# A change to a kernel

A Trainium2 kernel in raw Bass for eight cores. Each change is traced through the code before it is run; then its result is given, and at the end why.

## The inputs

From the reference program:

~~~python
kernel_name = 'mk_seq_preln_d1_jaxref_1024_888129'
def setup_inputs(seed: int = 0):
    np.random.seed(seed)
    _w = jnp.asarray
    def _L0_attn_setup():
        import jax, jax.numpy as jnp
        import numpy as np
        B, N, DIM = (2, 4096, 1024)
        H, DH, F = (16, 64, 256)
        key = jax.random.key(seed)
        ks = jax.random.split(key, 12)
        s = 1.0 / np.sqrt(DIM)
        inp = {'x': jax.random.normal(ks[0], (B, N, DIM), jnp.float32), 'Wq': jax.random.normal(ks[1], (DIM, H * DH), jnp.float32) * s, 'bq': jax.random.normal(ks[2], (H * DH,), jnp.float32) * 0.02, 'Wk': jax.random.normal(ks[3], (DIM, H * DH), jnp.float32) * s, 'bk': jax.random.normal(ks[4], (H * DH,), jnp.float32) * 0.02, 'Wv': jax.random.normal(ks[5], (DIM, H * DH), jnp.float32) * s, 'bv': jax.random.normal(ks[6], (H * DH,), jnp.float32) * 0.02, 'Wproj': jax.random.normal(ks[7], (H * DH, DIM), jnp.float32) * s, 'bproj': jax.random.normal(ks[8], (DIM,), jnp.float32) * 0.02, 'wq_feat': jax.random.normal(ks[9], (DH, F), jnp.float32) / np.sqrt(DH), 'wk_feat': jax.random.normal(ks[10], (DH, F), jnp.float32) / np.sqrt(DH)}
        return inp
    _L0_attn_in = _L0_attn_setup()
    def _L0_ffn_setup():
        import jax, jax.numpy as jnp
        import numpy as np
        D_MODEL = 1024
        D_FF = 4096
        NUM_EXPERTS = 8
        B, N = (16, 1024)
        key = jax.random.key(seed)
        ks = jax.random.split(key, 7)
        s_in = 1.0 / np.sqrt(D_MODEL)
        s_ff = 1.0 / np.sqrt(D_FF)
        return {'x': jax.random.normal(ks[0], (B, N, D_MODEL), dtype=jnp.float32), 'Wr': jax.random.uniform(ks[1], (D_MODEL, NUM_EXPERTS), jnp.float32, -s_in, s_in), 'br': jax.random.uniform(ks[2], (NUM_EXPERTS,), jnp.float32, -s_in, s_in), 'W1': jax.random.uniform(ks[3], (NUM_EXPERTS, D_MODEL, D_FF), jnp.float32, -s_in, s_in), 'b1': jax.random.uniform(ks[4], (NUM_EXPERTS, D_FF), jnp.float32, -s_in, s_in), 'W2': jax.random.uniform(ks[5], (NUM_EXPERTS, D_FF, D_MODEL), jnp.float32, -s_ff, s_ff), 'b2': jax.random.uniform(ks[6], (NUM_EXPERTS, D_MODEL), jnp.float32, -s_ff, s_ff)}
    _L0_ffn_in = _L0_ffn_setup()
    _d = {
        "L0_attn_x": _L0_attn_in["x"],
        "L0_attn_Wq": _L0_attn_in["Wq"],
        "L0_attn_bq": _L0_attn_in["bq"],
        "L0_attn_Wk": _L0_attn_in["Wk"],
        "L0_attn_bk": _L0_attn_in["bk"],
        "L0_attn_Wv": _L0_attn_in["Wv"],
        "L0_attn_bv": _L0_attn_in["bv"],
        "L0_attn_Wproj": _L0_attn_in["Wproj"],
        "L0_attn_bproj": _L0_attn_in["bproj"],
        "L0_attn_wq_feat": _L0_attn_in["wq_feat"],
        "L0_attn_wk_feat": _L0_attn_in["wk_feat"],
        "L0_ffn_Wr": _L0_ffn_in["Wr"],
        "L0_ffn_br": _L0_ffn_in["br"],
        "L0_ffn_W1": _L0_ffn_in["W1"],
        "L0_ffn_b1": _L0_ffn_in["b1"],
        "L0_ffn_W2": _L0_ffn_in["W2"],
        "L0_ffn_b2": _L0_ffn_in["b2"],
    }
    _x0 = _d["L0_attn_x"]
    _d["L0_attn_x"] = jax.random.normal(jax.random.fold_in(jax.random.key(seed), 1), (8, 8192, 1024), dtype=_x0.dtype)
    del _x0
    return _d
~~~

## The kernel

This version passes the check below.

~~~python
import contextlib
import numpy as np
import ml_dtypes
import concourse.bass as bass
import concourse.mybir as mybir
from concourse.bass_utils import run_bass_kernel_spmd
F32 = mybir.dt.float32
BF16 = mybir.dt.bfloat16
I32 = mybir.dt.int32
AF = mybir.ActivationFunctionType
ALU = mybir.AluOpType
AXX = mybir.AxisListType.X
N_CORES = 8
SEQ = 8192
D = 1024
H = 16
FD = 256
DFF = 4096
NEXP = 8
TG = 512
NG = SEQ // TG
NSUB = SEQ // 128
NU = 8 * NG
TC = 256
NCT = SEQ // TC
LAG_Q = 7
LAG_N = 2
LAG_P = 12
RING = 4
NSLOT = NU + LAG_P + 8
Y_ACT = range(52, 63)
KB = 1024
SMALL0 = 16512
MAIN0 = 20352
MAIN_END = MAIN0 + 204 * KB
W1_BLOCKS = [(0, 1), (1, 2), (2, 3), (3, 4), (4, 6), (6, 8),
             (8, 12), (12, 16), (16, 24), (24, 32)]
W2_BLOCKS = [(0, 8), (8, 18), (18, 25), (25, 32)]
TILES = [(0, 1), (2,)] + [(h, h + 1) for h in range(3, NCT - 1, 2)] + [(NCT - 1,)]
F1_ORDER = [(t, fc) for f0, f1e in W1_BLOCKS for t in range(2) for fc in range(f0, f1e)]
F1_ORDER += [(t, fc) for t in range(2, len(TILES)) for fc in range(32)]
F1_POS = {tf: i for i, tf in enumerate(F1_ORDER)}
F1_DONE = [max(F1_POS[(t, fc)] for fc in range(32)) + 1 for t in range(len(TILES))]
TILE_OF = {h: t for t, hs in enumerate(TILES) for h in hs}
def build_program():
    nc = bass.Bass("TRN2", target_bir_lowering=False)
    x_d = nc.dram_tensor("x", [SEQ, D], F32, kind="ExternalInput")
    wq_d = nc.dram_tensor("wq", [2, 128, 8, 512], F32, kind="ExternalInput")
    wk_d = nc.dram_tensor("wk", [2, 128, 8, 512], F32, kind="ExternalInput")
    wv_d = nc.dram_tensor("wv", [2, 128, 8, 512], F32, kind="ExternalInput")
    wp_d = nc.dram_tensor("wp", [2, 128, 8, 512], F32, kind="ExternalInput")
    bc_d = nc.dram_tensor("bcols", [128, 16], F32, kind="ExternalInput")
    bvr_d = nc.dram_tensor("bvrep", [128, D], F32, kind="ExternalInput")
    bpr_d = nc.dram_tensor("bprep", [128, D], F32, kind="ExternalInput")
    wqf_d = nc.dram_tensor("wqf", [128, FD], F32, kind="ExternalInput")
    wkf_d = nc.dram_tensor("wkf", [128, FD], F32, kind="ExternalInput")
    wr_d = nc.dram_tensor("wr", [128, 512], F32, kind="ExternalInput")
    rc_d = nc.dram_tensor("rconst", [128, 24], F32, kind="ExternalInput")
    w1_d = nc.dram_tensor("w1", [NEXP * 32, 128, D], F32, kind="ExternalInput")
    b1_d = nc.dram_tensor("b1", [NEXP * 32, 128], F32, kind="ExternalInput")
    w2_d = nc.dram_tensor("w2", [NEXP * DFF, D], F32, kind="ExternalInput")
    b2_d = nc.dram_tensor("b2", [NEXP * 32, 32], F32, kind="ExternalInput")
    eye_d = nc.dram_tensor("eyebf", [128, 128], BF16, kind="ExternalInput")
    out_d = nc.dram_tensor("out", [SEQ, D], F32, kind="ExternalOutput")
    x1_scr = nc.dram_tensor("x1scr", [SEQ, D], F32, kind="Internal")
    xn_scr = nc.dram_tensor("xnscr", [NG, 128, 8, TG], BF16, kind="Internal")
    y_scr = nc.dram_tensor("yscr", [SEQ, D], BF16, kind="Internal")
    ctx = contextlib.ExitStack()
    def at(name, shape, dt, off):
        return nc.alloc_sbuf_tensor_at(name, shape, dt, offset=off)
    small_at = [SMALL0]
    def small(name, shape, dt):
        n = 4 * int(np.prod(shape[1:]))
        t = at(name, shape, dt, small_at[0])
        small_at[0] += (n + 31) // 32 * 32
        assert small_at[0] <= MAIN0
        return t
    def main(name, shape, dt, kb):
        return at(name, shape, dt, MAIN0 + int(kb * KB))
    def sem(name):
        return ctx.enter_context(nc.semaphore(name))
    epscol = small("epscol", [128, 1], F32)
    seq128 = small("seq128", [128, 128], F32)
    part = small("part", [128, 1], F32)
    self32 = small("self32", [128, 136], F32)
    selb = small("selb", [128, 136], BF16)
    dsm = small("dsm", [128, 8], F32)
    rec = small("rec", [128, 8], F32)
    rc = small("rconst_s", [128, 24], F32)
    cand = small("cand", [128, 8], F32)
    smax = small("smax", [128, 1], F32)
    eseli = small("eseli", [128, 1], I32)
    b1selT = small("b1selT", [128, 32], F32)
    bcols = small("bcols_s", [128, 16], F32)
    bkc, bqc = bcols[:, 0:8], bcols[:, 8:16]
    warm = small("warm", [128, 1], F32)
    bst = small("bst", [128, 48], F32)
    mv = [small(f"mv{i}", [128, 8], F32) for i in range(2)]
    lnv = [small(f"lnv{i}", [128, 4], F32) for i in range(2)]
    rstd = [small(f"rstd{i}", [128, 4], F32) for i in range(2)]
    bsty = small("bsty", [128, 48], F32)
    mvy = small("mvy", [128, 8], F32)
    lnvy = small("lnvy", [128, 4], F32)
    rstdy = small("rstdy", [128, 4], F32)
    nmy = small("nmy", [128, 4], F32)
    nmry = small("nmry", [128, 4], F32)
    wk = main("wk_s", [128, 2, 8, 512], BF16, 0)
    wv = main("wv_s", [128, 2, 8, 512], BF16, 16)
    wq = main("wq_s", [128, 2, 8, 512], BF16, 32)
    wp = main("wp_s", [128, 2, 8, 512], BF16, 48)
    xnT = [main(f"xnT{i}", [128, 8, TG], BF16, 64 + 8 * i) for i in range(2)]
    kT = main("kT", [128, 8, TG], BF16, 80)
    v = [main(f"v{i}", [128, 4, H, 65], BF16, 88 + 8.125 * i) for i in range(2)]
    kp = [main(f"kp{i}", [128, 2, 1024], BF16, 104.25 + 4 * i) for i in range(2)]
    ctxacc = main("ctxacc", [128, 32, 65], F32, 112.25)
    xa = [main(f"xa{i}", [128, D], F32, 128.25 + 4 * i) for i in range(8)]
    xn = [main(f"xn{i}", [128, 4, D], BF16, 160.25 + 8 * i) for i in range(2)]
    bvrep = main("bvrep_s", [128, D], F32, 176.25)
    attk = [main(f"attk{i}", [128, 4, D], BF16, 8 * i) for i in range(2)]
    yacc = main("yacc", [128, D], F32, 122)
    attT = [main(f"attT{i}", [128, 8, TG], BF16, 16 + 8 * i) for i in range(2)]
    qT = main("qT", [128, 8, TG], BF16, 80)
    xb = [main(f"xb{i}", [128, D], F32, 88 + 4 * i) for i in range(8)]
    wr = main("wr_s", [128, 512], F32, 120)
    qp = [main(f"qp{i}", [128, 2048], BF16, 128.25 + 4 * i) for i in range(RING)]
    y = [main(f"y{i}", [128, D], BF16, 172.25 + 2 * i) for i in range(8)]
    b0 = 188.25
    eye = main("eye", [128, 128], BF16, b0)
    wqf = main("wqf_s", [128, FD], BF16, b0 + 0.25)
    wkf = main("wkf_s", [128, FD], BF16, b0 + 0.75)
    ctxT = main("ctxT", [128, 32, 65], BF16, b0 + 1.25)
    bprep = main("bprep_s", [128, D], F32, b0 + 7.25)
    dsb = main("dsb", [128, TG], F32, b0 + 11.25)
    w1 = main("w1_s", [128, 32, 8, 128], BF16, 0)
    yta = main("yta", [128, 8, 2 * TC], BF16, 64)
    ytb = main("ytb", [128, 8, TC], BF16, 72)
    x1c = [main(f"x1c{i}", [128, D], F32, 76 + 4 * i) for i in range(3)]
    b2rep = main("b2rep", [128, D], F32, 88)
    w2a = main("w2a", [128, 18, D], BF16, 92)
    w2b = main("w2b", [128, 14, D], BF16, 176)
    w2 = [w2a[:, i, :] for i in range(18)] + [w2b[:, i, :] for i in range(14)]
    hb = [main(f"hb{i}", [128, 32, TC], BF16, 128 + 16 * i) for i in range(3)]
    PF = [ctx.enter_context(nc.psum_tensor(f"pf{i}", [128, 1024], F32)) for i in range(2)]
    PK = ctx.enter_context(nc.psum_tensor("pk", [128, 512], F32))
    PV = ctx.enter_context(nc.psum_tensor("pv", [128, 512], F32))
    PN = ctx.enter_context(nc.psum_tensor("pn", [128, 1024], F32))
    PC, PT = PN[:, 0:512], PN[:, 512:1024]
    W_ALT = NU - LAG_P - LAG_Q + 1
    PTb = [b.bitcast(BF16) for b in (PT, PC, PF[1][:, 0:512], PF[1][:, 512:1024])]
    PNv = PN[:, :].rearrange("p (b c) -> p b c", c=512)[:, :, 0:260
                                                        ].rearrange("p b (k d) -> p b k d", d=65)
    PKV = [PK[:, :], PV[:, :]]
    P1 = [PF[0][:, 0:512], PF[0][:, 512:1024], PF[1][:, 0:512], PF[1][:, 512:1024]]
    P2 = [PK[:, :], PV[:, :], PC, PT]
    s_eye = sem("s_eye")
    s_bc = sem("s_bcols")
    s_bv = sem("s_bv")
    s_const = sem("s_const")
    s_wkf = sem("s_wkf")
    s_wqf = sem("s_wqf")
    s_wk = [sem(f"s_wk{i}") for i in range(2)]
    s_wv = [sem(f"s_wv{i}") for i in range(2)]
    s_wq = sem("s_wq")
    s_wp = sem("s_wp")
    s_ms = sem("s_memset")
    s_d = sem("s_dve_chain")
    s_xa = [sem(f"s_xa{i}") for i in range(8)]
    s_va = sem("s_va")
    s_ln = sem("s_ln")
    s_rstd = sem("s_rstd")
    s_aff = sem("s_aff")
    s_tp = sem("s_tp")
    s_tev = sem("s_tev")
    s_xtr = [sem(f"s_xtr{i}") for i in range(2)]
    s_xst = [sem(f"s_xst{i}") for i in range(2)]
    s_kmm = sem("s_kmm")
    s_kev = sem("s_kev")
    s_vmm = sem("s_vmm")
    s_vev = sem("s_vev")
    s_kf = sem("s_kf")
    s_kexp = sem("s_kexp")
    s_ctx = sem("s_ctx")
    s_cev = sem("s_cev")
    s_xnl = [sem(f"s_xnl{i}") for i in range(2)]
    s_qmm = sem("s_qmm")
    s_qev = sem("s_qev")
    s_qf = sem("s_qf")
    s_qexp = sem("s_qexp")
    s_n = sem("s_n")
    s_att = sem("s_att")
    s_atr = [sem(f"s_atr{i}") for i in range(4)]
    s_pr = sem("s_pr")
    s_xb = [sem(f"s_xb{i}") for i in range(8)]
    s_xbp = sem("s_xbp")
    s_x1 = sem("s_x1")
    s_x1st = [sem(f"s_x1st{i}") for i in range(8)]
    s_vy = sem("s_vy")
    s_rstdy = sem("s_rstdy")
    s_yd = sem("s_y_dve")
    s_ya = sem("s_y_act")
    s_nmr = sem("s_nmr")
    s_yacc = sem("s_yacc")
    s_ysm = sem("s_ysm")
    s_wr = sem("s_wr")
    s_yst = [sem(f"s_yst{i}") for i in range(8)]
    s_rdve = sem("s_router_dve")
    s_rpe = sem("s_router_pe")
    s_gb1 = sem("s_gb1")
    s_gb2 = sem("s_gb2")
    s_gw1 = [sem(f"s_gw1_{i}") for i in range(len(W1_BLOCKS))]
    s_gw2 = [sem(f"s_gw2_{i}") for i in range(4)]
    s_yta = sem("s_yta")
    s_ytb = sem("s_ytb")
    s_x1c = [sem(f"s_x1c{i}") for i in range(3)]
    s_f1 = sem("s_f1")
    s_hev = sem("s_hev")
    s_f2 = sem("s_f2")
    s_oc = sem("s_oc")
    s_ost = [sem(f"s_ost{i}") for i in range(3)]
    N_CONST = 2
    def p_bank(w):
        return PK[:, :] if w >= W_ALT and w % 2 == 1 else PV[:, :]
    def wait_y(eng, n):
        if n in Y_ACT:
            eng.wait_ge(s_ya, n - Y_ACT[0] + 1)
        elif n < Y_ACT[0]:
            eng.wait_ge(s_yd, n + 1)
        else:
            eng.wait_ge(s_yd, n + 1 - len(Y_ACT))
    def sp_prog(sp):
        def load_xa(n):
            if n >= 8:
                sp.wait_ge(s_aff, n - 7)
            sp.dma_start(out=xa[n % 8][:, :], in_=x_d[n * 128:(n + 1) * 128, :]
                         ).then_inc(s_xa[n % 8], 16)
        def load_xn(g):
            sp.wait_ge(s_xst[g % 2], 16 * (NG // 2))
            if g < 2:
                sp.wait_ge(s_vmm, 8 * (NG - 1 + g))
            else:
                sp.wait_ge(s_qmm, 8 * (g - 1))
            sp.dma_start(out=xnT[g % 2][:, :, :], in_=xn_scr[g]).then_inc(s_xnl[g % 2], 16)
        sp.dma_start(out=eye[:, :], in_=eye_d[:, :]).then_inc(s_eye, 16)
        for n in range(4):
            load_xa(n)
        sp.dma_start(out=bcols[:, :], in_=bc_d[:, :]).then_inc(s_bc, 16)
        sp.wait_ge(s_wk[0], 16)
        sp.dma_start(out=bvrep[:, :], in_=bvr_d[:, :]).then_inc(s_bv, 16)
        for n in range(4, 8):
            load_xa(n)
        sp.wait_ge(s_wv[1], 16)
        for n in range(8, 16):
            load_xa(n)
        sp.dma_start(out=bprep[:, :], in_=bpr_d[:, :]).then_inc(s_const, 16)
        sp.dma_start(out=rc[:, :], in_=rc_d[:, :]).then_inc(s_const, 16)
        for g in range(NG):
            if 4 <= g + 2 < NG:
                for s in range(4):
                    load_xa(4 * (g + 2) + s)
            if g < 2:
                sp.wait_ge(s_tev, 8 * (g + 1))
            else:
                for s in range(4):
                    sp.wait_ge(s_aff, 4 * g + s + 1)
                    if s == 0:
                        sp.wait_ge(s_kmm, 8 * (g - 1))
                        sp.wait_ge(s_vmm, 8 * (g - 1))
                        sp.wait_ge(s_xst[g % 2], 16 * (g // 2))
                    sp.dma_start_transpose(out=xnT[g % 2][:, :, s * 128:(s + 1) * 128],
                                           in_=xn[g % 2][:, s, :]).then_inc(s_xtr[g % 2], 16)
                sp.wait_ge(s_xtr[g % 2], 64 * (g // 2))
            sp.dma_start(out=xn_scr[g], in_=xnT[g % 2][:, :, :]).then_inc(s_xst[g % 2], 16)
        load_xn(0)
        load_xn(1)
        for u in range(NSLOT + 1):
            if u % 8 == 1 and 2 <= (u + 15) // 8 < NG:
                load_xn((u + 15) // 8)
            if u % 2 == 1 and 0 <= (u - LAG_P + 8) // 2 < NSUB:
                n = (u - LAG_P + 8) // 2
                if n < 8:
                    sp.wait_ge(s_cev, NU)
                    sp.wait_ge(s_qf, 2 * (u - 2))
                else:
                    wait_y(sp, n - 8)
                    sp.wait_ge(s_x1st[n % 8], 16 * (n // 8))
                sp.dma_start(out=xb[n % 8][:, :], in_=x_d[n * 128:(n + 1) * 128, :]
                             ).then_inc(s_xb[n % 8], 16)
            if u >= 10 and (u - 10) % 8 < 4 and (u - 10) // 8 < NG:
                g, s = (u - 10) // 8, (u - 10) % 8
                sp.wait_ge(s_att, 8 * (g + 1))
                if g >= 2:
                    sp.wait_ge(s_pr, 8 * (g - 1))
                sp.dma_start_transpose(out=attT[g % 2][:, :, s * 128:(s + 1) * 128],
                                       in_=attk[g % 2][:, s, :]).then_inc(s_atr[s], 16)
            if u % 2 == 0 and 0 <= (u - LAG_P - 2) // 2 < NSUB:
                n = (u - LAG_P - 2) // 2
                sp.wait_ge(s_x1, 2 * n + 2)
                sp.dma_start(out=x1_scr[n * 128:(n + 1) * 128, :], in_=xb[n % 8][:, :]
                             ).then_inc(s_x1st[n % 8], 16)
            w = u - LAG_P - 6
            if w >= 0 and w % 4 < 2 and w // 4 < NSUB // 2:
                n = 2 * (w // 4) + w % 4
                wait_y(sp, n)
                sp.dma_start(out=y_scr[n * 128:(n + 1) * 128, :], in_=y[n % 8][:, :]
                             ).then_inc(s_yst[n % 8], 16)
            if u == 3:
                sp.wait_ge(s_cev, NU)
                sp.dma_start(out=wr[:, :], in_=wr_d[:, :]).then_inc(s_wr, 16)
            if u in (NU - 9, NU - 8, NU - 1):
                t = (NU - 9, NU - 8, NU - 1).index(u)
                sp.wait_ge(s_qmm, NU if t == 2 else NU - 8)
                load_yt(sp, t, t)
        sp.wait_ge(s_gw1[5], 16)
        for n in range(3):
            load_x1(sp, n)
        for h in range(NCT):
            if h == 0:
                sp.wait_ge(s_f1, F1_DONE[1])
                load_yt(sp, 3, 0)
                load_yt(sp, 4, 1)
                load_yt(sp, NCT - 1, 2)
            elif h == 3 or (h % 2 == 0 and 4 <= h < NCT - 4):
                a = h + 3 - h % 2
                sp.wait_ge(s_f1, F1_DONE[TILE_OF[a] - 1])
                load_yt(sp, a, 0)
                load_yt(sp, a + 1, 1)
            for n in (2 * h, 2 * h + 1):
                sp.wait_ge(s_oc, 2 * n + 2)
                sp.dma_start(out=out_d[n * 128:(n + 1) * 128, :], in_=x1c[n % 3][:, :]
                             ).then_inc(s_ost[n % 3], 16)
                if n + 3 < NSUB:
                    sp.wait_ge(s_ost[n % 3], 16 * (n // 3 + 1))
                    load_x1(sp, n + 3)
        for i in range(3):
            sp.wait_ge(s_ost[i], 16 * len(range(i, NSUB, 3)))
    def load_yt(sp, h, i):
        for n in (2 * h, 2 * h + 1):
            sp.wait_ge(s_yst[n % 8], 16 * (n // 8 + 1))
        if i == 2:
            sp.dma_start_transpose(out=ytb[:, :, :], in_=y_scr[h * TC:(h + 1) * TC, :]
                                   ).then_inc(s_ytb, 16)
        else:
            sp.dma_start_transpose(out=yta[:, :, i * TC:(i + 1) * TC],
                                   in_=y_scr[h * TC:(h + 1) * TC, :]).then_inc(s_yta, 16)
    def load_x1(sp, n):
        sp.wait_ge(s_x1st[n % 8], 16 * (n // 8 + 1))
        sp.dma_start(out=x1c[n % 3][:, :], in_=x1_scr[n * 128:(n + 1) * 128, :]
                     ).then_inc(s_x1c[n % 3], 16)
    def act_prog(act):
        n_ln = [0]
        def rstd_of(s_var, n_var, var, ln, out, s_out):
            act.wait_ge(s_var, n_var)
            act.activation(ln, var, AF.Ln, bias=epscol[:, :], scale=1.0).then_inc(s_ln, 1)
            n_ln[0] += 1
            act.wait_ge(s_ln, n_ln[0])
            act.activation(out, ln, AF.Exp, bias=0.0, scale=-0.5).then_inc(s_out, 1)
        def rstd_0(s):
            rstd_of(s_va, s + 1, mv[0][:, 2 * s + 1:2 * s + 2], lnv[0][:, s:s + 1],
                    rstd[0][:, s:s + 1],
                    s_rstd)
        def rstd_a(g):
            rstd_of(s_va, 4 * (g + 1), mv[g % 2][:, 1:8:2], lnv[g % 2][:, 0:4],
                    rstd[g % 2][:, 0:4], s_rstd)
        def rstd_y(j):
            s = 2 * (j % 2)
            rstd_of(s_vy, 2 * (j + 1), mvy[:, 2 * s + 1:2 * s + 4:2], lnvy[:, s:s + 2],
                    rstdy[:, s:s + 2], s_rstdy)
        def rstd_y1(n):
            s = n % 4
            rstd_of(s_vy, n + 1, mvy[:, 2 * s + 1:2 * s + 2], lnvy[:, s:s + 1],
                    rstdy[:, s:s + 1], s_rstdy)
        def apply_y(n):
            s = n % 4
            c = 2 * (n - Y_ACT[0])
            act.activation(nmy[:, s:s + 1], mvy[:, 2 * s:2 * s + 1], AF.Copy, bias=0.0,
                           scale=-1.0).then_inc(s_nmr, 1)
            act.wait_ge(s_rstdy, n // 2 + 1 + n // (NSUB - 1))
            act.wait_ge(s_nmr, c + 1)
            act.activation(nmry[:, s:s + 1], nmy[:, s:s + 1], AF.Identity, bias=0.0,
                           scale=rstdy[:, s:s + 1]).then_inc(s_nmr, 1)
            act.wait_ge(s_nmr, c + 2)
            act.wait_ge(s_yacc, n - 7)
            act.wait_ge(s_yst[n % 8], 16 * (n // 8))
            act.activation(y[n % 8][:, :], xb[n % 8][:, :], AF.Identity,
                           bias=nmry[:, s:s + 1], scale=rstdy[:, s:s + 1]).then_inc(s_ya, 1)
        def t_ev(g, p):
            n, s, half = 8 * g + p, p // 2, p % 2
            act.wait_ge(s_tp, n + 1)
            act.activation(xnT[g][:, 4 * half:4 * half + 4, s * 128:(s + 1) * 128],
                           PTb[n % 4][:, 0:512].rearrange("p (c t) -> p c t", t=128),
                           AF.Copy).then_inc(s_tev, 1)
        def k_ev(g, p):
            act.wait_ge(s_kmm, 8 * g + p + 1)
            act.activation(kT[:, p, :], PKV[p % 2] if g == 0 else PK[:, :], AF.Identity, bias=bkc[:, p:p + 1], scale=1.0
                           ).then_inc(s_kev, 1)
        def k_exp(g, p):
            n = 8 * g + p
            for par in range(2):
                act.wait_ge(s_kf, 2 * n + par + 1)
                if par == 0 and n >= 2:
                    act.wait_ge(s_ctx, n - 1)
                act.activation(kp[p % 2][:, par, :], PF[par][:, :], AF.Exp).then_inc(s_kexp, 1)
        def q_ev(n):
            act.wait_ge(s_qmm, n + 1)
            act.activation(qT[:, n % 8, :], PK[:, :], AF.Identity,
                           bias=bqc[:, n % 8:n % 8 + 1], scale=1.0).then_inc(s_qev, 1)
        def q_exp(u, fc):
            act.wait_ge(s_qf, 2 * u + fc + 1)
            if fc == 0 and u >= RING:
                act.wait_ge(s_n, u - RING + 1)
            act.activation(qp[u % RING][:, fc * 1024:(fc + 1) * 1024], PF[fc][:, :], AF.Exp
                           ).then_inc(s_qexp, 1)
        act.wait_ge(s_ms, 1)
        act.activation(warm[:, :], epscol[:, :], AF.Ln, bias=epscol[:, :], scale=1.0)
        rstd_0(0)
        for s in range(1, 4):
            rstd_0(s)
            t_ev(0, 2 * s - 2)
            t_ev(0, 2 * s - 1)
        t_ev(0, 6)
        t_ev(0, 7)
        act.wait_ge(s_bc, 16)
        for p in range(8):
            k_ev(0, p)
        for s in range(4):
            rstd_of(s_va, 5 + s, mv[1][:, 2 * s + 1:2 * s + 2], lnv[1][:, s:s + 1],
                    rstd[1][:, s:s + 1], s_rstd)
        for p in range(8):
            t_ev(1, p)
        for g in range(NG):
            for p in range(8):
                if g == 0 and p == 1:
                    rstd_a(2)
                k_exp(g, p)
                if g + 1 < NG:
                    k_ev(g + 1, p)
                elif p >= 1:
                    if p == 1:
                        act.wait_ge(s_const, 16 * N_CONST)
                    q_ev(p - 1)
                if p == 4 and g + 3 < NG:
                    rstd_a(g + 3)
        for u in range(NSLOT + 1):
            if u + LAG_Q < NU:
                q_ev(u + LAG_Q)
            if u < NU:
                q_exp(u, 0)
                q_exp(u, 1)
            w = u - LAG_P - 4
            if w == NU - 4:
                rstd_y1(NSUB - 2)
                apply_y(NSUB - 2)
                rstd_y1(NSUB - 1)
            elif w >= 0 and w % 4 == 0 and w < NU:
                rstd_y(w // 4)
                for n in (w // 2, w // 2 + 1):
                    if n in Y_ACT:
                        apply_y(n)
        act.wait_ge(s_gb1, 16)
        for n, (t, fc) in enumerate(F1_ORDER):
            act.wait_ge(s_f1, n + 1)
            for i, h in enumerate(TILES[t]):
                i_h = act.activation(hb[h % 3][:, fc, :], P1[n % 4][:, i * TC:(i + 1) * TC],
                                     AF.Relu, bias=b1selT[:, fc:fc + 1], scale=1.0)
            i_h.then_inc(s_hev, 1)
    def dve_prog(dve):
        n_d = [0]
        def mark(ins):
            n_d[0] += 1
            ins.then_inc(s_d, 1)
            return n_d[0]
        def stats_a(g, s):
            n = 4 * g + s
            dve.wait_ge(s_xa[n % 8], 16 * (n // 8 + 1))
            b = 12 * s
            dve.bn_stats(bst[:, b:b + 6], xa[n % 8][:, 0:512])
            c = mark(dve.bn_stats(bst[:, b + 6:b + 12], xa[n % 8][:, 512:1024]))
            dve.wait_ge(s_d, c)
            dve.bn_aggr(mv[g % 2][:, 2 * s:2 * s + 2],
                        bst[:, b:b + 12].rearrange("p (a b) -> p a b", b=6)
                        ).then_inc(s_va, 1)
        def apply_a(g, s):
            n = 4 * g + s
            if g < 2:
                dve.wait_ge(s_rstd, 4 * g + s + 1)
            elif s == 0:
                dve.wait_ge(s_rstd, g + 7)
            if g in (2, 3):
                dve.wait_ge(s_tp, 8 * (g - 2) + 2 * s + 2)
            elif g >= 4 and s == 0:
                dve.wait_ge(s_xtr[g % 2], 64 * (g // 2 - 1))
            dve.tensor_scalar(xn[g % 2][:, s, :], xa[n % 8][:, :],
                              mv[g % 2][:, 2 * s:2 * s + 1], rstd[g % 2][:, s:s + 1], ALU.subtract, ALU.mult).then_inc(s_aff, 1)
        def c_acc(g, p):
            src = PC[:, 0:260].rearrange("p (a b) -> p a b", b=65)
            dst = ctxacc[:, 4 * p:4 * p + 4, :]
            dve.wait_ge(s_ctx, 8 * g + p + 1)
            if g == 0:
                dve.tensor_copy(dst, src).then_inc(s_cev, 1)
            else:
                dve.wait_ge(s_cev, 8 * (g - 1) + p + 1)
                if g < NG - 1:
                    dve.tensor_tensor(dst, src, dst, ALU.add).then_inc(s_cev, 1)
                else:
                    dve.tensor_tensor(ctxT[:, 4 * p:4 * p + 4, :], src, dst, ALU.add
                                      ).then_inc(s_cev, 1)
        def v_ev(g, p):
            s, half = p % 4, p // 4
            if g == 0 and p == 0:
                dve.wait_ge(s_bv, 16)
            dve.wait_ge(s_vmm, 8 * g + p + 1)
            dve.tensor_tensor(v[g % 2][:, s, half * 8:half * 8 + 8, 0:64],
                              (PKV[p % 2] if g == 0 else PV[:, :])
                              .rearrange("p (a b) -> p a b", b=64),
                              bvrep[:, half * 512:half * 512 + 512]
                              .rearrange("p (a b) -> p a b", b=64), ALU.add).then_inc(s_vev, 1)
        def att(n):
            g, p = n // 8, n % 8
            dve.wait_ge(s_n, n + 1)
            c = mark(dve.tensor_scalar(dsm[:, :].rearrange("p (b k) -> p b k", k=4),
                                       PNv[:, :, :, 64], 1e-6, None, ALU.add))
            dve.wait_ge(s_d, c)
            c = mark(dve.reciprocal(rec[:, :], dsm[:, :]))
            dve.wait_ge(s_d, c)
            if p == 0 and g >= 2:
                for s in range(4):
                    dve.wait_ge(s_atr[s], 16 * (g - 1))
            dve.tensor_tensor(attk[g % 2][:, :, p * 128:(p + 1) * 128]
                              .rearrange("p s (b d) -> p b s d", d=64),
                              PNv[:, :, :, 0:64],
                              rec[:, :].rearrange("p (b k) -> p b k", k=4).unsqueeze(3)
                              .to_broadcast([128, 2, 4, 64]), ALU.mult).then_inc(s_att, 1)
        def x1_ev(w):
            n, half = w // 2, w % 2
            dve.wait_ge(s_pr, w + 1)
            if half == 0:
                dve.wait_ge(s_xbp, n + 1)
            dst = xb[n % 8][:, half * 512:half * 512 + 512]
            dve.tensor_tensor(dst, p_bank(w), dst, ALU.add).then_inc(s_x1, 1)
        def stats_y(w):
            n, half = w // 2, w % 2
            s = n % 4
            b = 12 * s
            dve.wait_ge(s_x1, w + 1)
            c = mark(dve.bn_stats(bsty[:, b + 6 * half:b + 6 * half + 6],
                                  xb[n % 8][:, half * 512:half * 512 + 512]))
            if half == 1:
                dve.wait_ge(s_d, c)
                if n >= 4:
                    dve.wait_ge(s_rstdy, (n - 4) // 2 + 1)
                if n - 4 in Y_ACT:
                    dve.wait_ge(s_nmr, 2 * (n - 4 - Y_ACT[0]) + 1)
                dve.bn_aggr(mvy[:, 2 * s:2 * s + 2],
                            bsty[:, b:b + 12].rearrange("p (a b) -> p a b", b=6)
                            ).then_inc(s_vy, 1)
        def apply_y(n):
            s = n % 4
            dve.wait_ge(s_rstdy, n // 2 + 1 + n // (NSUB - 1))
            if n >= 8:
                dve.wait_ge(s_yacc, n - 7)
                dve.wait_ge(s_yst[n % 8], 16 * (n // 8))
            dve.tensor_scalar(y[n % 8][:, :], xb[n % 8][:, :], mvy[:, 2 * s:2 * s + 1],
                              rstdy[:, s:s + 1], ALU.subtract, ALU.mult).then_inc(s_yd, 1)
        dve.memset(epscol[:, :], 1e-5).then_inc(s_ms, 1)
        for i in range(2):
            dve.memset(v[i][:, :, :, 64:65], 1.0).then_inc(s_ms, 1)
        dve.memset(seq128[:, :], float(SEQ)).then_inc(s_ms, 1)
        for t in (self32, selb):
            dve.memset(t[:, 0:8], 0.0).then_inc(s_ms, 1)
            dve.memset(t[:, 8:16], 1.0).then_inc(s_ms, 1)
            dve.memset(t[:, 16:136], 0.0).then_inc(s_ms, 1)
        stats_a(0, 0)
        for s in range(1, 4):
            stats_a(0, s)
            apply_a(0, s - 1)
        apply_a(0, 3)
        v_ev(0, 0)
        for s in range(4):
            v_ev(0, s + 1)
            stats_a(1, s)
            if s >= 1:
                apply_a(1, s - 1)
        v_ev(0, 5)
        apply_a(1, 3)
        v_ev(0, 6)
        v_ev(0, 7)
        for s in range(4):
            stats_a(2, s)
        for g in range(NG):
            for p in range(8):
                if p > 0:
                    c_acc(g, p - 1)
                elif g > 0:
                    c_acc(g - 1, 7)
                if g + 1 < NG:
                    v_ev(g + 1, p)
                if g == 0 and 1 <= p < 5:
                    apply_a(2, p - 1)
                if g + 3 < NG:
                    if p < 4:
                        stats_a(g + 3, p)
                    else:
                        apply_a(g + 3, p - 4)
        for u in range(NSLOT + 1):
            if u == 0:
                c_acc(NG - 1, 7)
            if 0 <= u - LAG_N < NU:
                att(u - LAG_N)
            if 0 <= u - LAG_P < NU:
                x1_ev(u - LAG_P)
                stats_y(u - LAG_P)
            w = u - LAG_P - 5
            if w >= 0 and w % 4 < 2 and w // 4 < NSUB // 2:
                n = 2 * (w // 4) + w % 4
                if n not in Y_ACT:
                    apply_y(n)
        dve.wait_ge(s_wr, 16)
        dve.wait_ge(s_ysm, 1)
        dve.scalar_tensor_tensor(dsb[:, :], PT, 1.0, wr[:, :], ALU.mult,
                                 ALU.mult, accum_out=part[:, :]).then_inc(s_rdve, 1)
        dve.wait_ge(s_rpe, 1)
        c = mark(dve.reduce_max(smax[:, :], PF[0][:, 0:8], axis=AXX))
        dve.wait_ge(s_d, c)
        c = mark(dve.scalar_tensor_tensor(cand[:, :], PF[0][:, 0:8], smax[:, :], rc[:, 8:16],
                                          ALU.is_ge, ALU.mult))
        dve.wait_ge(s_d, c)
        dve.reduce_max(eseli[:, :], cand[:, :], axis=AXX).then_inc(s_rdve, 1)
        dve.wait_ge(s_gb2, 16)
        for n in range(NSUB):
            xt = x1c[n % 3]
            dve.wait_ge(s_x1c[n % 3], 16 * (n // 3 + 1))
            c = mark(dve.tensor_tensor(xt[:, :], xt[:, :], b2rep[:, :], ALU.add))
            dve.wait_ge(s_d, c)
            for half in range(2):
                dve.wait_ge(s_f2, 2 * n + half + 1)
                dst = xt[:, half * 512:half * 512 + 512]
                dve.tensor_tensor(dst, (P1 if n // 2 == 1 else P2)[2 * (n % 2) + half], dst, ALU.add).then_inc(s_oc, 1)
    def pe_prog(pe):
        def t_a(g, p):
            n, s, half = 8 * g + p, p // 2, p % 2
            if half == 0:
                pe.wait_ge(s_aff, 4 * g + s + 1)
            if n >= 4:
                pe.wait_ge(s_tev, n - 3)
            for c in range(4):
                c0 = (4 * half + c) * 128
                i_t = pe.transpose(PTb[n % 4][:, c * 128:(c + 1) * 128],
                                   xn[g % 2][:, s, c0:c0 + 128], eye[:, :])
            i_t.then_inc(s_tp, 1)
        def k_proj(g, p):
            if p == 0 and g < 2:
                pe.wait_ge(s_tev, 8 * (g + 1))
            elif p == 0:
                pe.wait_ge(s_xtr[g % 2], 64 * (g // 2))
            if g == 0:
                if p >= 2:
                    pe.wait_ge(s_kev, p - 1)
            elif g == 1 and p == 0:
                pe.wait_ge(s_vev, 8)
            else:
                pe.wait_ge(s_kev, 8 * g + p)
            if g == 0 and p % 4 == 0:
                pe.wait_ge(s_wk[p // 4], 16)
            for dc in range(8):
                i_k = pe.matmul(PKV[p % 2] if g == 0 else PK[:, :],
                                wk[:, p // 4, dc, (p % 4) * 128:(p % 4) * 128 + 128],
                                xnT[g % 2][:, dc, :], start=(dc == 0), stop=(dc == 7))
            i_k.then_inc(s_kmm, 1)
        def v_proj(g, p):
            s, half = p % 4, p // 4
            if g == 0 and s == 0:
                pe.wait_ge(s_wv[half], 16)
            if g == 0 and p < 2:
                pe.wait_ge(s_kev, 7 + p)
            elif g == 0:
                pe.wait_ge(s_vev, p - 1)
            else:
                pe.wait_ge(s_vev, 8 * g + p)
            for dc in range(8):
                i_v = pe.matmul(PKV[p % 2] if g == 0 else PV[:, :], xnT[g % 2][:, dc, s * 128:(s + 1) * 128],
                                wv[:, half, dc, :],
                                start=(dc == 0), stop=(dc == 7))
            i_v.then_inc(s_vmm, 1)
        def k_feat(g, p):
            n = 8 * g + p
            pe.wait_ge(s_kev, n + 1)
            if n >= 1:
                pe.wait_ge(s_kexp, 2 * n)
            for s in range(4):
                for par in range(2):
                    i_f = pe.matmul(PF[par][:, s * 256:(s + 1) * 256],
                                    kT[64 * par:64 * par + 64, p, s * 128:(s + 1) * 128],
                                    wkf[64 * par:64 * par + 64, :], start=True, stop=True)
                    if s == 3:
                        i_f.then_inc(s_kf, 1)
        def k_ctx(g, p):
            n = 8 * g + p
            pe.wait_ge(s_kexp, 2 * n + 2)
            if p == 0:
                pe.wait_ge(s_vev, 8 * (g + 1))
            if n >= 1:
                pe.wait_ge(s_cev, n)
            for i in range(4):
                par, fc = i // 2, i % 2
                for s in range(4):
                    f0 = s * 256 + fc * 128
                    i_c = pe.matmul(PC[:, 65 * i:65 * i + 65],
                                    kp[p % 2][:, par, f0:f0 + 128],
                                    v[g % 2][:, s, 2 * p + par, :],
                                    start=(s == 0), stop=(s == 3))
            i_c.then_inc(s_ctx, 1)
        def q_proj(n):
            g, p = n // 8, n % 8
            if p == 0:
                pe.wait_ge(s_xnl[g % 2], 16 * (g // 2 + 1))
            if n == 0:
                pe.wait_ge(s_wq, 16)
                pe.wait_ge(s_kev, NU)
            else:
                pe.wait_ge(s_qev, n)
            for dc in range(8):
                i_q = pe.matmul(PK[:, :], wq[:, p // 4, dc, (p % 4) * 128:(p % 4) * 128 + 128],
                                xnT[g % 2][:, dc, :], start=(dc == 0), stop=(dc == 7))
            i_q.then_inc(s_qmm, 1)
        def q_feat(u):
            pe.wait_ge(s_qev, u + 1)
            for fc in range(2):
                if u >= 1:
                    pe.wait_ge(s_qexp, 2 * u - 1 + fc)
                elif fc == 0:
                    pe.wait_ge(s_kexp, 2 * NU)
                for par in range(2):
                    i_f = pe.matmul(PF[fc][:, par * 512:(par + 1) * 512],
                                    wqf[64 * par:64 * par + 64, fc * 128:(fc + 1) * 128],
                                    qT[64 * par:64 * par + 64, u % 8, :], start=True, stop=True)
                i_f.then_inc(s_qf, 1)
        def num(n):
            p = n % 8
            pe.wait_ge(s_cev, NU)
            if n >= 1:
                pe.wait_ge(s_att, n)
            pe.wait_ge(s_qexp, 2 * n + 2)
            for par in range(2):
                for s in range(4):
                    c0 = par * 512 + s * 65
                    for fc in range(2):
                        f0 = fc * 1024 + par * 512 + s * 128
                        i_n = pe.matmul(PN[:, c0:c0 + 65], qp[n % RING][:, f0:f0 + 128],
                                        ctxT[:, 4 * p + 2 * par + fc, :],
                                        start=(fc == 0), stop=(fc == 1))
            i_n.then_inc(s_n, 1)
        def proj(w):
            g, s, half = w // 8, (w % 8) // 2, w % 2
            if half == 0:
                pe.wait_ge(s_atr[s], 16 * (g + 1))
            if w == 0:
                pe.wait_ge(s_wp, 16)
                pe.wait_ge(s_vev, NU)
            elif w > W_ALT + 1:
                pe.wait_ge(s_x1, w - 1)
            elif w >= W_ALT and w % 2 == 1:
                pe.wait_ge(s_qev, NU)
            else:
                pe.wait_ge(s_x1, w)
            for dc in range(8):
                i_p = pe.matmul(p_bank(w), attT[g % 2][:, dc, s * 128:(s + 1) * 128],
                                wp[:, half, dc, :],
                                start=(dc == 0), stop=(dc == 7))
            i_p.then_inc(s_pr, 1)
        def y_sum0():
            pe.wait_ge(s_yacc, NSUB - 8)
            for half in range(2):
                pe.matmul(PT, self32[:, 8 - 8 * half:136 - 8 * half],
                          yacc[:, half * 512:half * 512 + 512], start=False, stop=False)
        def y_sum(n):
            if n == NSUB - 8:
                pe.wait_ge(s_ms, 10)
                pe.wait_ge(s_att, NU)
            wait_y(pe, n)
            for half in range(2):
                i_s = pe.matmul(PT, selb[:, 8 - 8 * half:136 - 8 * half],
                                y[n % 8][:, half * 512:half * 512 + 512],
                                start=(n == NSUB - 8 and half == 0),
                                stop=(n == NSUB - 1 and half == 1))
            if n == NSUB - 1:
                i_s.then_inc(s_ysm, 1)
        pe.wait_ge(s_eye, 16)
        for p in range(8):
            t_a(0, p)
        for p in range(8):
            k_proj(0, p)
        for p in range(8):
            v_proj(0, p)
            if p >= 4:
                t_a(1, 2 * p - 8)
                t_a(1, 2 * p - 7)
        pe.wait_ge(s_tev, 16)
        pe.wait_ge(s_wkf, 16)
        pe.wait_ge(s_ms, 3)
        for g in range(NG):
            for p in range(8):
                k_feat(g, p)
                if g + 1 < NG:
                    k_proj(g + 1, p)
                elif p >= 1:
                    q_proj(p - 1)
                if p > 0:
                    k_ctx(g, p - 1)
                elif g > 0:
                    k_ctx(g - 1, 7)
                if g + 1 < NG:
                    v_proj(g + 1, p)
        pe.wait_ge(s_wqf, 16)
        for u in range(NSLOT):
            if 0 <= u - LAG_N < NU:
                num(u - LAG_N)
            if 0 <= u - LAG_P < NU:
                proj(u - LAG_P)
            if u + LAG_Q < NU:
                q_proj(u + LAG_Q)
            if u == 0:
                k_ctx(NG - 1, 7)
            if u < NU:
                q_feat(u)
            if u - LAG_P in (NU - 5, NU - 1):
                n = NSUB - 8 if u - LAG_P == NU - 5 else NSUB - 6
                y_sum(n)
                y_sum(n + 1)
        y_sum0()
        for n in range(NSUB - 4, NSUB):
            y_sum(n)
        pe.wait_ge(s_const, 16 * N_CONST)
        pe.matmul(PF[0][:, 0:8], seq128[:, :], rc[:, 0:8], start=True, stop=False)
        pe.wait_ge(s_rdve, 1)
        pe.matmul(PF[0][:, 0:8], part[:, 0:1].to_broadcast([128, 128]), rc[:, 16:24],
                  start=False, stop=True).then_inc(s_rpe, 1)
        pe.wait_ge(s_x1, NU)
        for i in range(60):
            pe.matmul(PV[:, 0:128], selb[:, 0:128], selb[:, 8:136], start=True, stop=True)
        def f1(t, fc):
            n = F1_POS[(t, fc)]
            if n >= 4:
                pe.wait_ge(s_hev, n - 3)
            yt = yta if len(TILES[t]) == 2 else ytb
            for dc in range(8):
                i_f = pe.matmul(P1[n % 4][:, 0:TC * len(TILES[t])], w1[:, fc, dc, :],
                                yt[:, dc, :], start=(dc == 0), stop=(dc == 7))
            i_f.then_inc(s_f1, 1)
        def f2(h, k, fc0, fc1):
            st, half = k // 2, k % 2
            for fc in range(fc0, fc1):
                i_f = pe.matmul(P1[k] if h == 1 else P2[k], hb[h % 3][:, fc, st * 128:(st + 1) * 128],
                                w2[fc][:, half * 512:half * 512 + 512],
                                start=(fc == 0), stop=(fc == 31))
            if fc1 == 32:
                i_f.then_inc(s_f2, 1)
        for b, (f0, f1e) in enumerate(W1_BLOCKS):
            pe.wait_ge(s_gw1[b], 16)
            for t in range(2):
                if b == 0 and t == 0:
                    pe.wait_ge(s_yta, 32)
                elif b == 0:
                    pe.wait_ge(s_ytb, 16)
                for fc in range(f0, f1e):
                    f1(t, fc)
        pe.wait_ge(s_hev, F1_DONE[0])
        for q, (f0, f1e) in enumerate(W2_BLOCKS):
            pe.wait_ge(s_gw2[q], 16)
            for h in range(2):
                if q == 0 and h == 1:
                    pe.wait_ge(s_hev, F1_DONE[1])
                for k in range(4):
                    f2(h, k, f0, f1e)
        for h in range(2, NCT):
            pe.wait_ge(s_hev, F1_DONE[TILE_OF[h]])
            for k in range(4):
                pe.wait_ge(s_oc, k + 1 if h == 2 else 4 * (h - 1) + k + 1)
                f2(h, k, 0, 32)
            if h == 2:
                pe.wait_ge(s_oc, 8)
                pe.wait_ge(s_yta, 64)
                for fc in range(32):
                    f1(2, fc)
            if h % 2 == 1 and h + 2 < NCT:
                t = TILE_OF[h + 2]
                if len(TILES[t]) == 2:
                    pe.wait_ge(s_yta, 32 * t)
                else:
                    pe.wait_ge(s_ytb, 32)
                for fc in range(32):
                    f1(t, fc)
    def pool_prog(pool):
        def y_add(n):
            wait_y(pool, n)
            if n == 0:
                pool.tensor_copy(yacc[:, :], y[0][:, :]).then_inc(s_yacc, 1)
            else:
                pool.wait_ge(s_yacc, n)
                pool.tensor_tensor(yacc[:, :], yacc[:, :], y[n % 8][:, :], ALU.add
                                   ).then_inc(s_yacc, 1)
        pool.wait_ge(s_xa[0], 16)
        for i in range(2):
            pool.dma_start(out=wk[:, i, :, :], in_=wk_d[i]).then_inc(s_wk[i], 16)
        pool.dma_start(out=wkf[:, :], in_=wkf_d[:, :]).then_inc(s_wkf, 16)
        for i in range(2):
            pool.dma_start(out=wv[:, i, :, :], in_=wv_d[i]).then_inc(s_wv[i], 16)
        pool.dma_start(out=wqf[:, :], in_=wqf_d[:, :]).then_inc(s_wqf, 16)
        pool.wait_ge(s_kmm, 32)
        pool.dma_start(out=wq[:, :, :, :], in_=wq_d.rearrange("i p d c -> p i d c")).then_inc(s_wq, 16)
        pool.wait_ge(s_kmm, 48)
        pool.dma_start(out=wp[:, :, :, :], in_=wp_d.rearrange("i p d c -> p i d c")).then_inc(s_wp, 16)
        pool.wait_ge(s_const, 16 * N_CONST)
        pool.wait_ge(s_kmm, NU)
        for n in range(NSUB):
            pool.wait_ge(s_xb[n % 8], 16 * (n // 8 + 1))
            pool.tensor_tensor(xb[n % 8][:, :], xb[n % 8][:, :], bprep[:, :], ALU.add
                               ).then_inc(s_xbp, 1)
            if n >= 8:
                y_add(n - 8)
        pool.wait_ge(s_rdve, 2)
        r = pool.value_load(eseli[0:1, 0:1])
        for b, (f0, f1e) in enumerate(W1_BLOCKS):
            pool.dma_start(out=w1[:, f0:f1e, :, :],
                           in_=w1_d[bass.ds(r + f0, f1e - f0), :, :]
                           .rearrange("f p (d c) -> p f d c", c=128)).then_inc(s_gw1[b], 16)
            if b == 0:
                pool.dma_start(out=b1selT[:, :],
                               in_=b1_d[bass.ds(r, 32), :].rearrange("a (b f) -> (a b) f", f=32)
                               ).then_inc(s_gb1, 16)
        for i in range(8):
            pool.wait_ge(s_x1st[i], 16 * (NSUB // 8))
        pool.dma_start(out=b2rep[:, :],
                       in_=b2_d[bass.ds(r, 32), :].rearrange("a b -> (a b)")
                       .unsqueeze(0).partition_broadcast(128)
                       ).then_inc(s_gb2, 16)
        for i in range(8):
            pool.wait_ge(s_yst[i], 16 * (NSUB // 8))
        w2_src = w2_d.rearrange("(k p) c -> p k c", p=128)
        for q, (f0, f1e) in enumerate(W2_BLOCKS):
            dst = w2a[:, f0:f1e, :] if f1e <= 18 else w2b[:, f0 - 18:f1e - 18, :]
            pool.dma_start(out=dst, in_=w2_src[:, bass.ds(r + f0, f1e - f0), :]
                           ).then_inc(s_gw2[q], 16)
    with nc.Block() as block:
        block.sync(sp_prog)
        block.scalar(act_prog)
        block.vector(dve_prog)
        block.tensor(pe_prog)
        block.gpsimd(pool_prog)
    ctx.close()
    return nc
_NC_CACHE = {}
def _get_nc():
    if "nc" not in _NC_CACHE:
        _NC_CACHE["nc"] = build_program()
    return _NC_CACHE["nc"]
def _stage_inputs(L0_attn_x, L0_attn_Wq, L0_attn_bq, L0_attn_Wk, L0_attn_bk, L0_attn_Wv,
                  L0_attn_bv, L0_attn_Wproj, L0_attn_bproj, L0_attn_wq_feat,
                  L0_attn_wk_feat, L0_ffn_Wr, L0_ffn_br, L0_ffn_W1, L0_ffn_b1,
                  L0_ffn_W2, L0_ffn_b2):
    f32 = np.float32
    def c(a):
        return np.ascontiguousarray(np.asarray(a, dtype=f32))
    def rows(a):
        return np.ascontiguousarray(np.broadcast_to(c(a).reshape(1, -1), (128, a.size)))
    x = c(L0_attn_x)
    wqf = np.ascontiguousarray(np.concatenate([c(L0_attn_wq_feat)] * 2, axis=0))
    wkf = np.ascontiguousarray(np.concatenate([c(L0_attn_wk_feat)] * 2, axis=0))
    eyebf = np.eye(128, dtype=np.float32).astype(ml_dtypes.bfloat16)
    wrt = c(L0_ffn_Wr).T
    wr = np.zeros((128, 512), dtype=f32)
    wr[0:NEXP] = wrt[:, 0:512]
    wr[NEXP:2 * NEXP] = wrt[:, 512:1024]
    rconst = np.zeros((128, 24), dtype=f32)
    rconst[0, 0:8] = c(L0_ffn_br)
    rconst[:, 8:16] = 32.0 * (7.0 - np.arange(8, dtype=f32))[None, :]
    for j in range(2):
        rconst[NEXP * j:NEXP * (j + 1), 16:24] = np.eye(NEXP, dtype=f32)
    def halves(a):
        return np.ascontiguousarray(c(a).reshape(8, 128, 2, 512).transpose(2, 1, 0, 3))
    common = {
        "wq": halves(L0_attn_Wq), "wk": halves(L0_attn_Wk), "wv": halves(L0_attn_Wv),
        "wp": halves(L0_attn_Wproj), "bcols": np.ascontiguousarray(np.concatenate(
            [c(L0_attn_bk).reshape(8, 128).T, c(L0_attn_bq).reshape(8, 128).T], axis=1)),
        "bvrep": rows(L0_attn_bv), "bprep": rows(L0_attn_bproj),
        "wqf": wqf, "wkf": wkf, "wr": wr, "rconst": rconst,
        "w1": np.ascontiguousarray(c(L0_ffn_W1)[::-1].reshape(NEXP, 8, 128, 32, 128)
                                   .transpose(0, 3, 2, 1, 4)).reshape(NEXP * 32, 128, D),
        "b1": np.ascontiguousarray(c(L0_ffn_b1)[::-1].reshape(NEXP, 32, 128).transpose(0, 2, 1)
                                   ).reshape(NEXP * 32, 128),
        "w2": np.ascontiguousarray(c(L0_ffn_W2)[::-1]).reshape(NEXP * DFF, D),
        "b2": np.ascontiguousarray(c(L0_ffn_b2)[::-1]).reshape(NEXP * 32, 32),
        "eyebf": eyebf,
    }
    in_maps = []
    for core in range(N_CORES):
        m = dict(common)
        m["x"] = np.ascontiguousarray(x[core])
        in_maps.append(m)
    return in_maps
def kernel(**inputs):
    nc = _get_nc()
    in_maps = _stage_inputs(**inputs)
    res = run_bass_kernel_spmd(nc, in_maps, core_ids=list(range(N_CORES)))
    out = np.stack([np.asarray(r["out"], dtype=np.float32) for r in res.results], axis=0)
    return out
~~~

## The check

Each version is built for the chip and then run in the instruction-level simulator with its race detector on. The run must end, and the outputs must be finite and agree with the reference within bounds. A version can fail by a data race, a semaphore race, a deadlock, NaN or inf, wrong values, a read of memory that it has not written, or a refusal by the build. The simulator fills memory that was never written with NaN and refuses most reads of bytes that still belong to an earlier tile.

## Change 1, to the kernel above

~~~diff
--- before.py
+++ after.py
@@ -28,7 +28,7 @@
 LAG_P = 12
 RING = 4
 NSLOT = NU + LAG_P + 8
-Y_ACT = range(52, 63)
+Y_ACT = range(56, 63)
 KB = 1024
 SMALL0 = 16512
 MAIN0 = 20352
@@ -285,13 +285,11 @@
                     sp.wait_ge(s_x1st[n % 8], 16 * (n // 8))
                 sp.dma_start(out=xb[n % 8][:, :], in_=x_d[n * 128:(n + 1) * 128, :]
                              ).then_inc(s_xb[n % 8], 16)
-            if u >= 10 and (u - 10) % 8 < 4 and (u - 10) // 8 < NG:
-                g, s = (u - 10) // 8, (u - 10) % 8
-                sp.wait_ge(s_att, 8 * (g + 1))
-                if g >= 2:
-                    sp.wait_ge(s_pr, 8 * (g - 1))
-                sp.dma_start_transpose(out=attT[g % 2][:, :, s * 128:(s + 1) * 128],
-                                       in_=attk[g % 2][:, s, :]).then_inc(s_atr[s], 16)
+            if 10 <= u < NU + 2 and (u - 10) % 8 < 4:
+                tr_att(sp, (u - 10) // 8, (u - 10) % 8)
+            elif u == NU + 2:
+                for s in range(4):
+                    tr_att(sp, NG - 1, s)
             if u % 2 == 0 and 0 <= (u - LAG_P - 2) // 2 < NSUB:
                 n = (u - LAG_P - 2) // 2
                 sp.wait_ge(s_x1, 2 * n + 2)
@@ -333,6 +331,12 @@
                     load_x1(sp, n + 3)
         for i in range(3):
             sp.wait_ge(s_ost[i], 16 * len(range(i, NSUB, 3)))
+    def tr_att(sp, g, s):
+        sp.wait_ge(s_att, 8 * (g + 1))
+        if g >= 1:
+            sp.wait_ge(s_pr, 8 * (g - 1) + 2 * s + 1)
+        sp.dma_start_transpose(out=attT[g % 2][:, :, s * 128:(s + 1) * 128],
+                               in_=attk[g % 2][:, s, :]).then_inc(s_atr[s], 16)
     def load_yt(sp, h, i):
         for n in (2 * h, 2 * h + 1):
             sp.wait_ge(s_yst[n % 8], 16 * (n // 8 + 1))
@@ -457,6 +461,8 @@
                     if n in Y_ACT:
                         apply_y(n)
         act.wait_ge(s_gb1, 16)
+        for i in range(2):
+            act.wait_ge(s_yst[i], 16 * (NSUB // 8))
         for n, (t, fc) in enumerate(F1_ORDER):
             act.wait_ge(s_f1, n + 1)
             for i, h in enumerate(TILES[t]):
~~~

### Trace

1. The diff, hunk by hunk.
- Hunk 1: `Y_ACT` goes from range(52, 63) to range(56, 63). Touches `wait_y`, `s_ya`, `s_yd`, `s_nmr`, and the engine that writes `y[n % 8]` for n = 52..55.
- Hunk 2: the attT transpose schedule on SP. Groups 0..14 keep their slots; group 15's four transposes are now all issued at u = NU+2 = 130. Touches `attT`, `attk`, `s_atr`.
- Hunk 3: new helper `tr_att`. The wait `s_pr >= 8*(g-1)` for g >= 2 becomes `s_pr >= 8*(g-1)+2*s+1` for g >= 1.
- Hunk 4: ACT waits `s_yst[0]`, `s_yst[1]` >= 128 before the f1 evacuations into `hb`.

2. Coverage of hunk 2. NU = 128, NG = 16. `10 <= u < 130` with (u-10) % 8 < 4 gives g = 0 at u = 10..13, g = 7 at u = 66..69, g = 14 at u = 122..125. At u = 130 the first test is false and the `elif` issues g = 15, s = 0..3. Every (g, s) is issued once, so `s_atr[s]` still ends at 256.

3. Write-after-read on attT. `tr_att(g, s)` overwrites `attT[g % 2]` columns s*128.., last read by `proj(w)` with w = 8(g-2)+2s and +1. That needs `s_pr >= 8(g-2)+2s+2`, at most 8(g-1). The new value 8(g-1)+2s+1 is larger for every s. For g = 0 and 1 the bytes (main 16..32 KiB) were `wv`; `s_att >= 8` follows num(7), which PE issues after the last `v_proj`, and matmuls complete in program order. Closed by the stronger wait.

4. Can the stronger wait be met in the ordinary slots? It needs proj(w) done with w = 8(g-1)+2s. SP issues it at u = 10+8g+s = w+18-s. What proj(w) needs from SP:
- `s_atr[s] >= 16g`: transpose (g-1, s), eight slots earlier.
- `s_x1 >= w`: x1_ev(w-1) follows x1_ev(w-2) on DVE, which waits `s_xbp >= n+1`, n = (w-1)//2. Pool needs the `xb[n]` load, at SP slot 2n+5 <= w+4, and before it y_add(n-9), long done.
- PE program order: proj(w) is at PE slot w+12, behind q_proj up to w+18 and y work. q_proj(w+18) has group at most (8g+16)//8 = g+2 only if w+18 >= 8g+16, that is 2s+10 >= 16, s = 3.
Is that a cycle? g = 1, s = 3: w = 6, wait `s_pr >= 7`, SP slot 21. proj(6) is at PE slot 18; earlier slots issue q_proj up to 17+7 = 24. q_proj(24) is group 3 and waits `s_xnl[1] >= 32`, from `load_xn(3)`. That load has (u+15)//8 = 3, u % 8 = 1, so u = 9, before slot 21. In general load_xn(G) is at u = 8G-15; G = g+2 gives 8g+1 < 8g+13. No cycle.
- DVE order: x1_ev(w-1) at slot w+11 sits behind apply_y at slots up to w+10, which wait `s_yst` of row n-8, stored about eleven slots earlier in SP numbering. SP has issued those already.

5. Group 15 at u = 130. Waits: `s_att >= 128` and `s_pr >= 113, 115, 117, 119`. proj(118) is group 14, PE slot 130, with `s_atr[3] >= 240` from SP slot 125. att(127) is at DVE slot 129, behind x1_ev(116). x1_ev(117) needs `xb[58]`, loaded at u = 121. PE slot 130 lies behind no y_sum (first at u = 135). DVE apply_y up to slot 129: w = 112, n = 56, which is on ACT; n = 55 at w = 109 waits `s_yst[7] >= 96`, row 47, stored at u = 18+93 = 111. The transposes come before the x1 store of slot 130, which waits on nothing they need. All four complete their waits.

6. Concurrent transposes. The Trainium skill, "DMA: Bandwidth & Descriptors", warns of corruption between transposing streams from different queues. All transposes here, `load_yt` included, come from SP: one stream. Each of the four uses its own `s_atr[s]`.

7. Semaphore race on `s_atr[s]`: could transpose (g, s) add to the count while proj of group g-1 still waits for 16g? The new wait requires proj(8(g-1)+2s) finished, and that is the half-0 matmul holding `s_atr[s] >= 16g`. So transfer g-1 on that semaphore has fully landed first. DVE's `s_atr[s] >= 16*(g-1)` in att(8g) precedes `s_att >= 8(g+1)`, and transfer g-2 is the one counted since transfer g-1 is ordered after it. The write of `attk[g % 2]` stays guarded.

8. Hunk 1 counts. len = 7. DVE handles 0..55 and 63: `s_yd` ends at 57; `wait_y(63)` is 64-7 = 57. ACT handles 56..62: slot w = 112, 116, 120 give 56..61, and w = 124 gives `apply_y(62)`; `wait_y(62)` is 7 on `s_ya`. `s_nmr`: c = 0 for n = 56, 12 for n = 62, two increments each. DVE's `n - 4 in Y_ACT` covers n = 60..63, waits 1, 3, 5, 7.

9. Rows 52..55 on DVE. apply_y(n) runs at DVE slot 17+4(n//2)+n % 2: 121, 122, 125, 126. It reads `mvy`, `rstdy` slot n % 4. bn_aggr(n+4) overwrites `mvy`: for n = 52, w = 113, slot 125, after 121; for n = 55, w = 119, slot 131, after 126. Between read and overwrite, the DVE chain passes through `s_yd`-independent waits as for every row 0..51, among them `dve.wait_ge(s_d, c)` before bn_aggr, on a bn_stats issued after the read. ACT rewrites `rstdy[0:2]` in rstd_y(28), after `s_vy >= 58`; bn_aggr(57) at slot 127 follows both readers at 121 and 122. Likewise rstd_y(29) needs bn_aggr(59) at 131. `s_yacc >= n-7` and `s_yst` waits are the same in both forms.

10. Which waits leave ACT? `s_yst[4..7] >= 96` and `s_yacc` 45..48 for rows 52..55, beside ACT's waits there on its own `s_rstdy` and `s_nmr`. ACT's rows 60, 61, 62 wait `s_yst[4..6] >= 112` and `s_yacc >= 55` later. `hb[2]` spans 160..176 KiB and covers `y[0]` (172.25) and `y[1]` (174.25..176.25). Their last stores, rows 56 and 57, are now waited for explicitly by hunk 4. `y[2..7]` lie under `w2b`, guarded by Pool's eight `s_yst` waits.

11. Hunk 4 reachable? Each `s_yst[i]` gets 8 stores, 128 in total. Row 56 is stored at u = 130, row 57 at u = 131, both after `wait_y` on ACT's earlier apply_y. ACT reaches the new waits after its whole loop, and SP needs nothing from ACT's f1 section before slot 131. The value 128 is the final count, so no other increments can meet it.

12. Weighing. No fault was followed to a failure. The stronger `s_pr` wait was the deadlock candidate; steps 4 and 5 show every producer issued earlier on SP. The riskiest new access is the burst of four transposes into `attT[1]` at u = 130, closed by `sp.wait_ge(s_pr, 8 * (g - 1) + 2 * s + 1)` and `s_att >= 128`. The arithmetic for rows 52..55 moves to an equivalent form. The version is expected to pass.

Verdict before the run: it passes the check (chance of passing: 90 in 100).

### Result

The version passed the check.

## Why change 1 passed

A near version failed with a data race:

~~~text
RaceCondition: Single-core race (core 0)
WRITE(hb2_137) without proper synchronization with prior op READ(y1_113) that updates s_yst1 to 128, but this WRITE only waited on s_yst1 >= 112. The prior op is SDMA packets on HWDGE queue of SP (qSPDynamicHW) engines 0,1,2,3,4,5,6,7,8,9,10,11,12,13,14,15 (#405 on engine 0).
Prior Instruction I-1129 :  SP DMACopy out=[dt.bfloat16@yscr_set+7471104:[[1024, 128], [1, 1024]]] in=[dt.bfloat16@y1_113_set:[[1024, 128], [1, 1024]]] queue=qSPDynamicHW mode=Copy oob_is_err=True cce_op=AluOpType.bypass single_packet=False ant_dge_precooked=True  update:S[s_yst1]+=16
[cut]
~~~

From that version to this one:

~~~diff
--- before.py
+++ after.py
@@ -462,4 +462,6 @@
                         apply_y(n)
         act.wait_ge(s_gb1, 16)
+        for i in range(2):
+            act.wait_ge(s_yst[i], 16 * (NSUB // 8))
         for n, (t, fc) in enumerate(F1_ORDER):
             act.wait_ge(s_f1, n + 1)
~~~

The weak place is an SBUF overlap. `hb[2]` covers 160..176 KiB of main, `y[0]` starts at 172.25 and `y[1]` at 174.25. ACT writes `hb[h % 3]` for h = 2 in the second f1 tile.

The near version's message names the pair: WRITE(hb2_137) against I-1129. Its offset 7471104 is 57 × 128 × 1024, so it is the store of row 57 from `y[1]`. ACT's last wait there was apply_y(57), `16 * (n // 8)` = 112, and that store brings `s_yst1` to 128. The added `act.wait_ge(s_yst[i], 16 * (NSUB // 8))` waits for 128. The rule comes from the message: a write over a DMA's source must be ordered after that DMA.

The original kernel had the same overlap without this wait. It was likely protected by the group 15 transposes at u = 132 and 133, issued on SP after the store at u = 131. `proj` waits for them through `s_atr`, and PE runs f1 afterwards. The Trainium skill, "DMA: Bandwidth & Descriptors", says an earlier descriptor on one engine's queue has finished reading once a later one completes. Issuing all four transposes at u = 130 removed that cover. Row 56 likely stays covered by the `xb` load at u = 131.

On a chip. No chip run of this version is shown, and a pass in the simulator leaves that open.

The trace in hindsight. Step 10 decided it: it found `hb[2]` over `y[0]` and `y[1]` and closed it with the new `s_yst` waits. It raised the overlap under the `Y_ACT` change and did not see that moving the transposes likely made the wait necessary. Step 12 named the transposes into `attT[1]` as riskiest; the near run points at `hb[2]` over `y[1]`.

Step 4 is false in "stored about eleven slots earlier": apply_y(n) sits at slot 17+4(n//2)+n%2 and row n-8 is stored at 2+4(n//2)+n%2, fifteen slots earlier. Its "and y work" is also false: PE's first `y_sum` is at u = 135, and the proj it speaks of sit at PE slots up to 122. Its conclusion stands.

Step 9 leaned partly on "as for every row 0..51". The run settles, in the simulator, that neither this nor the stronger `s_pr` wait fails.

To carry over. When DMAs are moved earlier on a queue, list the stores that now come after the last transfer anyone waits for. For each, check that the next writer of its source bytes, under any aliased name, waits for that store's final semaphore count.
